# A change to a kernel

A Trainium2 kernel in Tile for eight cores. Each change is traced through the code before it is run; then its result is given, and at the end why.

## The inputs

From the reference program:

~~~python
kernel_name = 'mk_seq_postln_d1_jaxref_r8_814f01'
~~~

The reference program's inputs, by name, type and shape, before any split over the cores:

~~~text
L0_attn_x: bfloat16 [16, 512, 128]
L0_attn_Wq: bfloat16 [128, 1024]
L0_attn_Wk: bfloat16 [128, 1024]
L0_attn_Wv: bfloat16 [128, 1024]
L0_attn_Wg: bfloat16 [128, 1024]
L0_attn_Wo: bfloat16 [1024, 128]
L0_ffn_lin0_w: bfloat16 [128, 128]
L0_ffn_lin0_b: bfloat16 [128]
L0_ffn_swi1_w1: bfloat16 [128, 128]
L0_ffn_swi1_b1: bfloat16 [128]
L0_ffn_swi1_w2: bfloat16 [128, 128]
L0_ffn_swi1_b2: bfloat16 [128]
L0_ffn_gate_w: bfloat16 [8, 128]
L0_ffn_exp_w1: bfloat16 [8, 128, 128]
L0_ffn_exp_w3: bfloat16 [8, 128, 128]
L0_ffn_exp_w2: bfloat16 [8, 128, 128]
L0_ffn_sh_w1: bfloat16 [128, 256]
L0_ffn_sh_w3: bfloat16 [128, 256]
L0_ffn_sh_w2: bfloat16 [256, 128]
L0_ffn_lin1_w: bfloat16 [128, 128]
L0_ffn_lin1_b: bfloat16 [128]
L0_ffn_swi2_w1: bfloat16 [128, 128]
L0_ffn_swi2_b1: bfloat16 [128]
L0_ffn_swi2_w2: bfloat16 [128, 128]
L0_ffn_swi2_b2: bfloat16 [128]
~~~

## The kernel

This version passes the check below.

~~~python
import numpy as np
import ml_dtypes
import concourse.bass as bass
from concourse import mybir
BF = mybir.dt.bfloat16
FH = mybir.dt.float16
F32 = mybir.dt.float32
U16 = mybir.dt.uint16
ALU = mybir.AluOpType
AF = mybir.ActivationFunctionType
T = 512
D = 128
H = 8
G = 4
NC = 4
NE = 8
CORES = ("core_a", "core_b", "hbm")
LOW = (1, 2, 4, 8, 16)
def input_shard_spec():
    return {"L0_attn_x": (CORES, None, None)}
def _tables():
    p = np.arange(128)
    ident = np.eye(128, dtype=np.float32)
    place = np.zeros((128, 4, 128), np.float32)
    for j in range(4):
        place[32 * j:32 * j + 32, j, 32 * j:32 * j + 32] = np.eye(32)
    diag = np.tile(np.eye(32, dtype=np.float32), (4, 1))
    bf = np.concatenate([ident, place.reshape(128, 512), diag], axis=1).astype(ml_dtypes.bfloat16)
    masks = np.zeros((128, len(LOW), 16), np.uint16)
    s = p % 32
    for li, h in enumerate(LOW):
        for j in range(16):
            blk = j // h
            masks[:, li, j] = (s // (2 * h) == blk) & (s % (2 * h) < h)
    return bf, masks.reshape(128, -1)
def kernel(tc, ins, outs):
    nc = tc.nc
    out = outs[0]
    V, S, P, Y = nc.vector, nc.scalar, nc.gpsimd, nc.sync
    MM = nc.tensor.matmul
    tab_bf, tab_m = _tables()
    d_bf = nc.inline_tensor(tab_bf, name="tab_bf")
    d_m = nc.inline_tensor(tab_m, name="tab_m")
    from contextlib import ExitStack
    with ExitStack() as es:
        es.enter_context(tc.block(name="body", schedule_with_timeline_sim=True))
        cp = es.enter_context(tc.sbuf_pool(name="const", bufs=1))
        wp = es.enter_context(tc.sbuf_pool(name="work", bufs=2))
        pp = es.enter_context(tc.psum_pool(name="ps", bufs=2))
        xt = cp.tile([128, 2, NC, D], BF, name="xt")
        xin = ins["L0_attn_x"]
        def load_x(s):
            Y.dma_start(out=xt[:, s], in_=xin[s].rearrange("(c p) d -> p c d", p=128))
        load_x(0)
        tb = cp.tile([128, 128 + 512 + 32], BF, name="tb")
        S.dma_start(out=tb[:], in_=d_bf[:, :])
        mk = cp.tile([128, len(LOW), 16], U16, name="mk")
        ident = tb[:, 0:128]
        place = tb[:, 128:640].rearrange("p (j m) -> p j m", j=4)
        dmask = tb[:, 640:672]
        def load(name, eng, shape=None, pat=None, **kw):
            ap = ins[name]
            if pat:
                src = ap.rearrange(pat, **kw)
            else:
                src = ap[tuple(slice(None) for _ in ap.shape)]
            t = cp.tile(list(src.shape), BF, name="w_" + name)
            eng.dma_start(out=t[:], in_=src)
            return t
        wk = load("L0_attn_Wk", Y)
        wq = load("L0_attn_Wq", S)
        wg = load("L0_attn_Wg", Y)
        S.dma_start(out=mk[:].rearrange("p l j -> p (l j)"), in_=d_m[:, :])
        load_x(1)
        wv = load("L0_attn_Wv", Y)
        wo = load("L0_attn_Wo", S, pat="(h v) d -> v h d", v=128)
        lin0 = load("L0_ffn_lin0_w", Y)
        s1w1 = load("L0_ffn_swi1_w1", Y)
        s1w2 = load("L0_ffn_swi1_w2", Y)
        gw = load("L0_ffn_gate_w", Y)
        ew1 = load("L0_ffn_exp_w1", Y, pat="e d h -> d e h")
        ew3 = load("L0_ffn_exp_w3", Y, pat="e d h -> d e h")
        ew2 = load("L0_ffn_exp_w2", Y, pat="e h d -> h e d")
        shw1 = load("L0_ffn_sh_w1", Y)
        shw3 = load("L0_ffn_sh_w3", Y)
        shw2 = load("L0_ffn_sh_w2", Y, pat="(a h) d -> h a d", h=128)
        lin1 = load("L0_ffn_lin1_w", Y)
        s2w1 = load("L0_ffn_swi2_w1", Y)
        s2w2 = load("L0_ffn_swi2_w2", Y)
        bcol = cp.tile([128, 4], BF, name="bcol")
        for i, n in enumerate(("lin0_b", "swi1_b1", "swi1_b2", "lin1_b")):
            Y.dma_start(out=bcol[:, i:i + 1], in_=ins["L0_ffn_" + n].rearrange("(p o) -> p o", o=1))
        brow = cp.tile([1, 2, D], BF, name="brow")
        for i, n in enumerate(("swi2_b1", "swi2_b2")):
            Y.dma_start(out=brow[:, i, :], in_=ins["L0_ffn_" + n].rearrange("(o d) -> o d", o=1))
        ones = cp.tile([128, 128], BF, name="ones")
        V.memset(ones[:], 1.0)
        mhalf = cp.tile([128, 32], F32, name="mhalf")
        V.memset(mhalf[:], -0.5)
        bcf = cp.tile([128, 4], F32, name="bcf")
        S.activation(bcf[:, 0:1], mhalf[:, 0:1], AF.Sigmoid)
        xT = cp.tile([128, 2, T], BF, name="xT")
        def transpose_x(s):
            tp = pp.tile([128, T], BF, name="tp", tag="low", bufs=2)
            for c in range(NC):
                nc.tensor.transpose(tp[:, c * 128:(c + 1) * 128], xt[:, s, c, :], ident)
            V.tensor_copy(xT[:, s, :], tp[:])
        transpose_x(0)
        wvo = cp.tile([128, H, D], BF, name="wvo")
        def make_wvo():
            wvT = cp.tile([128, H, D], BF, name="wvT")
            for hh in range(2):
                tp = pp.tile([128, T], BF, name="tp", tag="low", bufs=2)
                for j in range(4):
                    h = hh * 4 + j
                    nc.tensor.transpose(tp[:, j * 128:(j + 1) * 128], wv[:, h * 128:(h + 1) * 128], ident)
                V.tensor_copy(wvT[:, hh * 4:hh * 4 + 4, :].rearrange("p h d -> p (h d)"), tp[:])
            for hh in range(2):
                ps = pp.tile([128, 4, D], F32, name="wvops", tag="A", bufs=2)
                for j in range(4):
                    MM(ps[:, j, :], wvT[:, hh * 4 + j, :], wo[:, hh * 4 + j, :], start=True, stop=True)
                V.tensor_copy(wvo[:, hh * 4:hh * 4 + 4, :], ps[:])
        def project(s, gr, st, first):
            q = wp.tile([128, T, G], BF, name="q", bufs=4)
            k = wp.tile([128, T, G], BF, name="k", bufs=4)
            al = wp.tile([128, T, G], FH, name="al", bufs=4)
            sqk = wp.tile([128, T, G], BF, name="sqk", bufs=3)
            sqq = wp.tile([128, T, G], BF, name="sqq", bufs=3)
            st.update(q=q, k=k, al=al, sqk=sqk, sqq=sqq)
            n = 0
            todo = [(k, wk, AF.Copy), (q, wq, AF.Copy), (al, wg, AF.Sigmoid)]
            if not first:
                todo = todo[2:] + todo[:2]
            for dst, w, f in todo:
                for j in range(G):
                    tag = "A" if first and n % 2 else "proj"
                    n += 1
                    ps = pp.tile([128, T], F32, name="proj", tag=tag, bufs=2)
                    h = gr * G + j
                    MM(ps[:], w[:, h * 128:(h + 1) * 128], xT[:, s, :], start=True, stop=True)
                    if first and dst is k:
                        V.tensor_copy(dst[:, :, j], ps[:])
                    else:
                        S.activation(dst[:, :, j], ps[:], f)
                        if not first and dst is not al:
                            S.activation((sqk if dst is k else sqq)[:, :, j], ps[:], AF.Square)
                    if j % 2:
                        yield
        def norms(st, x):
            sq = st["sq" + x]
            ps = pp.tile([128, NC, G], F32, name="ssps", tag="low", bufs=2)
            for c in range(NC):
                for g in range(G):
                    MM(ps[:, c, g:g + 1], sq[:, c * 128:(c + 1) * 128, g], ones[:, 0:1], start=True, stop=True)
            ss = wp.tile([128, NC, G], F32, name="ss" + x)
            V.tensor_scalar(ss[:], ps[:], 1e-24, None, ALU.max)
            r = wp.tile([128, NC, G], F32, name="r" + x)
            P.tensor_tensor(r[:].rearrange("p c g -> p (c g)"), ss[:].rearrange("p c g -> p (c g)"), mhalf[:, 0:NC * G], ALU.pow)
            st["r" + x] = r
        def obank(name, c, tags=("o", "proj")):
            tag = tags[c % 2]
            return pp.tile([128, G, D], F32, name=name, tag=tag, bufs=1 if tag == "o" else 2)
        def values(s, gr, st):
            v = wp.tile([128, NC, G, D], BF, name="v")
            st["v"] = v
            r = st["rk"]
            for c in range(NC):
                ps = obank("vps", c, ("o", "proj") if st["first"] else ("A", "A"))
                MM(ps[:], xT[:, s, c * 128:(c + 1) * 128], wvo[:, gr * G:(gr + 1) * G, :], start=True, stop=True)
                if c % 2:
                    for g in range(G):
                        S.activation(v[:, c, g, :], ps[:, g, :], AF.Copy, scale=r[:, c, g:g + 1])
                else:
                    V.tensor_tensor(v[:, c], ps[:], r[:, c, :].unsqueeze(2).to_broadcast([128, G, D]), ALU.mult)
                yield
        def attend(st):
            q, k, al = st["q"], st["k"], st["al"]
            Q = wp.tile([128, T, G], BF, name="Q")
            pw = {1: al}
            for h in (2, 4, 8, 16, 32, 64, 128):
                pw[h] = wp.tile([128, T // h, G], FH, name="P%d" % h)
            ad = wp.tile([128, G, NC, 32], BF, name="ad")
            A = wp.tile([128, G, NC, 128], BF, name="A")
            off = wp.tile([128, G, 6, 128], BF, name="off")
            st.update(A=A, off=off)
            V.tensor_tensor(Q[:], q[:], al[:], ALU.mult)
            for h in (1, 2, 4, 8, 16, 32, 64):
                Pe = pw[h][:].rearrange("p (n two) g -> p n two g", two=2)
                P.tensor_tensor(pw[2 * h][:], Pe[:, :, 0, :], Pe[:, :, 1, :], ALU.mult)
            ps = pp.tile([128, G, NC, 32], F32, name="low0", tag="low", bufs=2)
            for g in range(G):
                for c in range(NC):
                    for j in range(4):
                        t0 = c * 128 + 32 * j
                        MM(ps[32 * j:32 * j + 32, g, c, :], k[:, t0:t0 + 32, g], q[:, t0:t0 + 32, g], start=True, stop=True,
                           tile_position=(0, 32 * j))
            V.tensor_tensor(ad[:].rearrange("p g c j -> p (g c) j"), ps[:].rearrange("p g c j -> p (g c) j"),
                            dmask.unsqueeze(1).to_broadcast([128, G * NC, 32]), ALU.mult)
            yield
            def up(h):
                Pe = pw[h][:].rearrange("p (n two) g -> p n two g", two=2)
                n = T // (2 * h)
                Qv = Q[:].rearrange("p (n two h) g -> p n two h g", two=2, h=h)
                Kv = k[:].rearrange("p (n two h) g -> p n two h g", two=2, h=h)
                q0 = {64: 1, 128: 1}.get(h, 0)
                k1 = {64: 3, 128: 1}.get(h, n)
                if h == 1:
                    V.tensor_tensor(Qv[:, :, 1, 0, :], Qv[:, :, 1, 0, :], Pe[:, :, 0, :], ALU.mult)
                    V.tensor_tensor(Kv[:, :, 0, 0, :], Kv[:, :, 0, 0, :], Pe[:, :, 1, :], ALU.mult)
                else:
                    V.tensor_tensor(Qv[:, q0:, 1, :, :], Qv[:, q0:, 1, :, :],
                                    Pe[:, q0:, 0, :].unsqueeze(2).to_broadcast([128, n - q0, h, G]), ALU.mult)
                    kp = P if h >= 32 and not st.get("lead") else V
                    kp.tensor_tensor(Kv[:, :k1, 0, :, :], Kv[:, :k1, 0, :, :],
                                    Pe[:, :k1, 1, :].unsqueeze(2).to_broadcast([128, k1, h, G]), ALU.mult)
            if st["first"]:
                S.activation(st["sqq"][:].rearrange("p t g -> p (t g)"), q[:].rearrange("p t g -> p (t g)"), AF.Square)
            for li, h in enumerate(LOW):
                ps = pp.tile([128, G, NC, 16], F32, name="low", tag="low", bufs=2)
                for g in range(G):
                    for c in range(NC):
                        for j in range(4):
                            t0 = c * 128 + 32 * j
                            rhs = Q[:, t0:t0 + 32, g].rearrange("p (n two h) -> p n two h", two=2, h=h)[:, :, 1, :]
                            MM(ps[32 * j:32 * j + 32, g, c, :], k[:, t0:t0 + 32, g], rhs, start=True, stop=True,
                               tile_position=(0, 32 * j))
                n = 16 // h
                adv = ad[:].rearrange("p g c (n two h) -> p (g c) n two h", two=2, h=h)[:, :, :, 1, :]
                V.copy_predicated(
                    adv,
                    mk[:, li, :].rearrange("p (n h) -> p n h", h=h).unsqueeze(1).to_broadcast([128, G * NC, n, h]),
                    ps[:].rearrange("p g c (n h) -> p (g c) n h", h=h))
                up(h)
                if h == 2:
                    norms(st, "k")
                if h == 8:
                    norms(st, "q")
                yield
            dg = []
            for g in range(G):
                ps = pp.tile([128, NC, 128], F32, name="Aps", tag="A", bufs=2)
                for j in range(4):
                    MM(ps[:, :, 32 * j:32 * j + 32], place[:, j, :], ad[:, g], start=(j == 0), stop=True, skip_group_check=True)
                dg.append(ps)
                for c in range(NC):
                    for b in (0, 64):
                        t0 = c * 128 + b
                        MM(ps[b:b + 32, c, b + 32:b + 64], k[:, t0:t0 + 32, g], Q[:, t0 + 32:t0 + 64, g], start=False, stop=True,
                           tile_position=(0, b), skip_group_check=True)
                S.activation(A[:, g], ps[:], AF.Copy)
            up(32)
            yield
            for g2 in range(2):
                ps = pp.tile([128, 2, NC, 64], F32, name="A64", tag="A", bufs=2)
                for gg in range(2):
                    g = g2 * 2 + gg
                    for c in range(NC):
                        t0 = c * 128
                        MM(ps[0:64, gg, c, :], k[:, t0:t0 + 64, g], Q[:, t0 + 64:t0 + 128, g], start=True, stop=True)
                S.activation(A[0:64, 2 * g2:2 * g2 + 2, :, 64:128], ps[0:64], AF.Copy)
            up(64)
            yield
            for g2 in range(2):
                ps = pp.tile([128, 2, 2, 128], F32, name="o128", tag="A", bufs=2)
                for gg in range(2):
                    g = g2 * 2 + gg
                    for b in range(2):
                        t0 = b * 256
                        MM(ps[:, gg, b, :], k[:, t0:t0 + 128, g], Q[:, t0 + 128:t0 + 256, g], start=True, stop=True)
                S.activation(off[:, 2 * g2:2 * g2 + 2, 0:2, :], ps[:], AF.Copy)
            up(128)
            yield
            for g in range(G):
                ps = pp.tile([128, 2, 256], F32, name="o256", tag="A", bufs=2)
                for b in range(2):
                    MM(ps[:, b, :], k[:, b * 128:(b + 1) * 128, g], Q[:, 256:512, g], start=True, stop=True)
                S.activation(off[:, g, 2:6, :].rearrange("p b t -> p (b t)"), ps[:].rearrange("p b t -> p (b t)"), AF.Copy)
            yield
        OFF = {(0, 1): 0, (2, 3): 1, (0, 2): 2, (0, 3): 3, (1, 2): 4, (1, 3): 5}
        def outputs(st, res, c0, c1, tags):
            A, off, v, r = st["A"], st["off"], st["v"], st["rq"]
            for c in range(c0, c1):
                ps = obank("ops", c, tags)
                for g in range(G):
                    for i in range(c + 1):
                        lhsT = A[:, g, c, :] if i == c else off[:, g, OFF[(i, c)], :]
                        MM(ps[:, g, :], lhsT, v[:, i, g, :], start=(i == 0), stop=(i == c))
                ob = wp.tile([128, G, D], BF, name="ob", bufs=5)
                V.tensor_tensor(ob[:], ps[:], r[:, c, :].unsqueeze(2).to_broadcast([128, G, D]), ALU.mult)
                for g in range(G):
                    MM(res[:, c, :], ident, ob[:, g, :], start=False, stop=True, skip_group_check=True)
                yield
        def layernorm(src, dst, n, on_act):
            st = wp.tile([128, NC, 6], F32, name="st", bufs=3)
            mv = wp.tile([128, NC, 2], F32, name="mv", bufs=3)
            for c in range(n):
                V.bn_stats(st[:, c, :], src[:, c, :])
            for c in range(n):
                V.bn_aggr(mv[:, c, :], st[:, c, :])
            ve = wp.tile([128, NC], F32, name="ve", bufs=3)
            V.tensor_scalar(ve[:, 0:n], mv[:, 0:n, 1], 1e-5, None, ALU.add)
            rs = wp.tile([128, NC], F32, name="rs", bufs=3)
            P.tensor_tensor(rs[:, 0:n], ve[:, 0:n], mhalf[:, 0:n], ALU.pow)
            if on_act:
                nm = wp.tile([128, NC], F32, name="nm", bufs=3)
                V.scalar_tensor_tensor(nm[:, 0:n], mv[:, 0:n, 0], -1.0, rs[:, 0:n], ALU.mult, ALU.mult)
            for c in range(n):
                if on_act:
                    S.activation(dst[:, c, :], src[:, c, :], AF.Identity, bias=nm[:, c:c + 1], scale=rs[:, c:c + 1])
                else:
                    V.tensor_scalar(dst[:, c, :], src[:, c, :], mv[:, c, 0:1], rs[:, c:c + 1], ALU.subtract, ALU.mult)
        gwT = cp.tile([128, NE], BF, name="gwT")
        def ffn(x1, n, tags, pool_sc, key):
            N = n * 128
            tb2, tb1, tby = tags
            nb = dict(proj=2, low=2, A=2, o=1, res=1)
            def p2():
                if n <= 2:
                    t = pp.tile([128, 2, N], F32, name="fp2", tag=tb2, bufs=nb[tb2])
                    return t[:, 0, :], t[:, 1, :]
                return [pp.tile([128, N], F32, name="fps%d" % i, tag=tb2, bufs=nb[tb2])[:] for i in range(2)]
            def p1(dt=F32):
                return pp.tile([128, N], dt, name="fp1", tag=tb1, bufs=nb[tb1])
            def wt(name, bufs=2, dt=BF):
                return wp.tile([128, T], dt, name=name, bufs=bufs)[:, 0:N]
            tp = p1(BF)
            for c in range(n):
                nc.tensor.transpose(tp[:, c * 128:(c + 1) * 128], x1[:, c, :], ident)
            x1T = wt("x1T")
            V.tensor_copy(x1T, tp[:])
            a = p1()
            MM(a[:], lin0[:], x1T, start=True, stop=True)
            h0 = wt("h0")
            S.activation(h0, a[:], AF.Identity, bias=bcf[:, 0:1])
            a = p2()
            MM(a[0], s1w1[:], h0, start=True, stop=True)
            MM(a[1], s1w2[:], h0, start=True, stop=True)
            sl = wt("sl", 5)
            S.activation(sl, a[0], AF.Silu, bias=bcf[:, 1:2])
            h1 = wt("h1")
            V.scalar_tensor_tensor(h1, a[1], bcf[:, 2:3], sl, ALU.add, ALU.mult)
            yield
            lg = pp.tile([128, n, NE], F32, name="lg", tag=tb1, bufs=nb[tb1])
            for c in range(n):
                MM(lg[:, c, :], h1[:, c * 128:(c + 1) * 128], gwT[:], start=True, stop=True)
            rt = lambda name, w=NE, dt=F32: wp.tile([128, NC, w], dt, name=name)[:, 0:n, :]
            lgs = rt("lgs")
            V.tensor_copy(lgs, lg[:])
            m8 = rt("m8")
            for c in range(n):
                V.max(m8[:, c, :], lgs[:, c, :])
            dl = rt("dl")
            V.tensor_tensor(dl, lgs, m8[:, :, 0:1].to_broadcast([128, n, NE]), ALU.subtract)
            th = rt("th")
            S.activation(th, dl, AF.Tanh, scale=0.5)
            keep = rt("keep")
            V.tensor_tensor(keep, lgs, m8[:, :, 3:4].to_broadcast([128, n, NE]), ALU.is_ge)
            den = rt("den")
            V.tensor_scalar(den, th, -1.0, 1.0, ALU.mult, ALU.add)
            V.reciprocal(den, den)
            ex = rt("ex")
            V.scalar_tensor_tensor(ex, th, 1.0, den, ALU.add, ALU.mult)
            V.tensor_tensor(ex, ex, keep, ALU.mult)
            sm = wp.tile([128, NC], F32, name="sm")[:, 0:n]
            V.tensor_reduce(sm, ex, mybir.AxisListType.X, ALU.add)
            rc = wp.tile([128, NC], F32, name="rc")[:, 0:n]
            V.reciprocal(rc, sm)
            cw = rt("cw", NE, BF)
            V.tensor_tensor(cw, ex, rc.unsqueeze(2).to_broadcast([128, n, NE]), ALU.mult)
            yield
            y = pp.tile([128, N], F32, name="y", tag=tby, bufs=nb[tby])
            order = [NE, NE + 1] + list(range(NE))
            for k, e in enumerate(order):
                a = p2()
                if e < NE:
                    MM(a[0], ew1[:, e, :], h1, start=True, stop=True)
                    MM(a[1], ew3[:, e, :], h1, start=True, stop=True)
                    w2 = ew2[:, e, :]
                else:
                    b = e - NE
                    MM(a[0], shw1[:, b * 128:(b + 1) * 128], h1, start=True, stop=True)
                    MM(a[1], shw3[:, b * 128:(b + 1) * 128], h1, start=True, stop=True)
                    w2 = shw2[:, b, :]
                sl = wt("sl", 5)
                S.activation(sl, a[0], AF.Silu)
                if e < NE:
                    cb = p1()
                    for c in range(n):
                        MM(cb[:, c * 128:(c + 1) * 128], cw[:, c, e:e + 1].to_broadcast([128, 128]), ident, start=True, stop=True)
                    cs = wt("cs", 4)
                    S.activation(cs, cb[:], AF.Copy)
                m = wt("m", 4)
                V.tensor_tensor(m, a[1], sl, ALU.mult)
                if e < NE:
                    sc = wt("sc", 4)
                    (P if pool_sc(e) else V).tensor_tensor(sc, cs, m, ALU.mult)
                    m = sc
                MM(y[:], w2, m, start=(k == 0), stop=(k == NE + 1))
                yield
            yb = wt("yb")
            S.activation(yb, y[:], AF.Copy)
            a = p1()
            MM(a[:], lin1[:], yb, start=True, stop=True)
            h2 = wt("h2")
            S.activation(h2, a[:], AF.Identity, bias=bcf[:, 3:4])
            a = p2()
            h2v = h2.rearrange("d (p c) -> d p c", c=n)
            x1v = x1T.rearrange("d (p c) -> d p c", c=n)
            for b, w in ((0, s2w1), (1, s2w2)):
                MM(a[b], ones[0:1, :], brow[:, b, :].unsqueeze(1).to_broadcast([1, n, D]), start=True, stop=True, skip_group_check=True)
                for c in range(n):
                    MM(a[b][:, c * 128:(c + 1) * 128], h2v[:, :, c], w[:], start=False, stop=True, skip_group_check=True)
            sl = wt("sl", 5)
            S.activation(sl, a[0], AF.Silu)
            pr = wt("pr")
            V.tensor_tensor(pr, a[1], sl, ALU.mult)
            xr = pp.tile([128, n, D], F32, name="xr", tag=tby, bufs=nb[tby])
            for c in range(n):
                MM(xr[:, c, :], x1v[:, :, c], ident, start=True, stop=True, skip_group_check=True)
            MM(xr[:].rearrange("p c d -> p (c d)"), ident, pr, start=False, stop=True, skip_group_check=True)
            layernorm(xr, fin[key].rearrange("p (c d) -> p c d", d=D), n, False)
            yield
        PARTS = ((0, 0, 4), (1, 0, 2), (1, 2, 2))
        every = [cp.tile([128, 8, n * D], BF, name="every%d" % i) for i, (_, _, n) in enumerate(PARTS)]
        fin = [cp.tile([128, n * D], BF, name="fin%d" % i)[:] for i, (_, _, n) in enumerate(PARTS)]
        def late_setup():
            transpose_x(1)
            yield
            make_wvo()
            yield
            tp = pp.tile([128, T], BF, name="tp", tag="low", bufs=2)
            nc.tensor.transpose(tp[:, 0:NE], gw[:], ident[0:NE, 0:NE])
            V.tensor_copy(gwT[:], tp[:, 0:NE])
            V.tensor_copy(bcf[:], bcol[:])
            yield
        def run(*gens):
            gens = list(gens)
            while gens:
                for g in list(gens):
                    if next(g, gens) is gens:
                        gens.remove(g)
        def chain(*parts):
            for p in parts:
                yield from p()
        def prep(s, gr, st, first=False):
            yield from project(s, gr, st, first)
            if first:
                V.tensor_tensor(st["sqk"][:], st["k"][:], st["k"][:], ALU.mult)
            yield
        def attn(s, gr, st):
            yield from attend(st)
            yield from values(s, gr, st)
        def start_res(s, tag, bufs):
            res = pp.tile([128, NC, D], F32, name="res", tag=tag, bufs=bufs)
            MM(res[:].rearrange("p c d -> p (c d)"), ident, xt[:, s].rearrange("p c d -> p (c d)"), start=True, stop=True,
               skip_group_check=True)
            return res
        def outs_ln(res, sts, c0, c1, x1, tags):
            for a in zip(*[outputs(st, res, c0, c1, tags) for st in sts]):
                yield
            layernorm(res[:, c0:c1], x1[:], c1 - c0, True)
            yield
        def new_x1(n):
            return wp.tile([128, NC, D], BF, name="x1", bufs=3)[:, 0:n, :]
        def send(i):
            s, c0, n = PARTS[i]
            with tc.collective(replica_groups=[list(range(8))], shared_outs=[every[i][:]], sems=1) as cc:
                (recv,) = cc.sems
                cc.remote_dma_broadcast_einops(every[i][:], fin[i], remote_sem=recv, repeat="R p f -> S p R f")
                cc.wait_inc(recv, 16, acquire=[every[i][:]])
            ov = out.rearrange("(r two) (c0 p c) d -> two c0 p r (c d)", two=2, p=128, c=n)[s, c0 // n]
            for hh, eng in ((0, Y), (1, S)):
                eng.dma_start(out=ov[:, 4 * hh:4 * hh + 4], in_=every[i][:, 4 * hh:4 * hh + 4, :])
        sts = [dict(first=i < 2, lead=i == 0) for i in range(4)]
        def steps(gen, n):
            for _ in range(n):
                if next(gen, gen) is gen:
                    return
                yield
        HALF = 5
        at = [attn(i // 2, i % 2, sts[i]) for i in range(4)]
        run(prep(0, 0, sts[0], True))
        run(steps(at[0], HALF), prep(0, 1, sts[1], True))
        run(late_setup())
        run(at[0], steps(at[1], HALF), prep(1, 0, sts[2]))
        run(at[1], steps(at[2], HALF), prep(1, 1, sts[3]))
        res0 = start_res(0, "res", 1)
        x10 = new_x1(4)
        run(outs_ln(res0, sts[:2], 0, 4, x10, ("o", "proj")))
        run(at[2], at[3])
        res1 = start_res(1, "A", 2)
        xa, xb = new_x1(2), new_x1(2)
        run(outs_ln(res1, sts[2:], 0, 2, xa, ("low", "low")))
        run(outs_ln(res1, sts[2:], 2, 4, xb, ("low", "low")))
        run(ffn(x10, 4, ("proj", "o", "res"), lambda e: True, 0))
        send(0)
        run(ffn(xa, 2, ("low", "A", "res"), lambda e: e % 2, 1),
            ffn(xb, 2, ("proj", "o", "A"), lambda e: e % 2, 2))
        send(1)
        send(2)
~~~

## The check

Each version is built for the chip and then run in the instruction-level simulator with its race detector on. The run must end, and the outputs must be finite and agree with the reference within bounds. A version can fail by a data race, a semaphore race, a deadlock, NaN or inf, wrong values, a read of memory that it has not written, or a refusal by the build. The simulator fills memory that was never written with NaN and refuses most reads of bytes that still belong to an earlier tile. Tile gives a tile its slot at its first write; tiles of one tag take their slots in the order in which the code first writes them, while other ready work may be reordered; a deadlock over slots is found when the kernel is built.

## Change 1, to the kernel above

~~~diff
--- before.py
+++ after.py
@@ -424,8 +424,6 @@
         every = [cp.tile([128, 8, n * D], BF, name="every%d" % i) for i, (_, _, n) in enumerate(PARTS)]
         fin = [cp.tile([128, n * D], BF, name="fin%d" % i)[:] for i, (_, _, n) in enumerate(PARTS)]
         def late_setup():
-            transpose_x(1)
-            yield
             make_wvo()
             yield
             tp = pp.tile([128, T], BF, name="tp", tag="low", bufs=2)
@@ -462,6 +460,9 @@
             yield
         def new_x1(n):
             return wp.tile([128, NC, D], BF, name="x1", bufs=3)[:, 0:n, :]
+        def tx1():
+            transpose_x(1)
+            yield
         def send(i):
             s, c0, n = PARTS[i]
             with tc.collective(replica_groups=[list(range(8))], shared_outs=[every[i][:]], sems=1) as cc:
@@ -480,10 +481,10 @@
         HALF = 5
         at = [attn(i // 2, i % 2, sts[i]) for i in range(4)]
         run(prep(0, 0, sts[0], True))
-        run(steps(at[0], HALF), prep(0, 1, sts[1], True))
+        run(steps(at[0], HALF), chain(lambda: prep(0, 1, sts[1], True), tx1, lambda: prep(1, 0, sts[2])))
         run(late_setup())
-        run(at[0], steps(at[1], HALF), prep(1, 0, sts[2]))
-        run(at[1], steps(at[2], HALF), prep(1, 1, sts[3]))
+        run(at[0], steps(at[1], HALF), prep(1, 1, sts[3]))
+        run(at[1], steps(at[2], HALF))
         res0 = start_res(0, "res", 1)
         x10 = new_x1(4)
         run(outs_ln(res0, sts[:2], 0, 4, x10, ("o", "proj")))
~~~

### Trace

1. The diff, hunk by hunk.
 - `late_setup` loses `transpose_x(1)` and its yield. This touches a `tp` tile of PSUM tag "low" and `xT[:, 1]`.
 - A generator `tx1` is added, with the same call and one yield.
 - Run 2 now pairs `steps(at[0], HALF)` with a chain of `prep(0,1)`, `tx1` and `prep(1,0)`. This touches q, k, al, sqk, sqq and PSUM tags "A" and "proj".
 - Run 4 swaps `prep(1,0)` for `prep(1,1)`, and run 5 loses its prep.

2. Names and generator mechanics. `chain` does `yield from p()`. Both lambdas return generators, and `tx1` is itself a generator function defined before `run(...)` is called. `prep(0,1)` yields 6 times in `project` (three weights, at j=1 and j=3) and once at its end, so 7. `tx1` yields once, and `prep(1,0)` 7 times. `steps` stops after 5. From round 6 the chain runs alone. Every part is consumed.

3. Does anything read `xT[:, 1]` before it is written? Its readers are `project(1, ...)` and `values(1, ...)`. The first is now `prep(1,0)` in rounds 9 to 15 of run 2. `V.tensor_copy(xT[:, s, :], tp[:])` with s=1 is traced in round 8. Its source `xt[:, 1]` comes from `load_x(1)`, traced among the weight loads. So the writer precedes each reader in code, and Tile's access tracking makes the matmul wait for the copy.

4. Does the moved `tp` meet a blocked "low" ring (2 slots)? Trips of `at[0]` under HALF=5: low0; h=1; h=2 with `norms(st,"k")`; h=4; h=8 with `norms(st,"q")`. All end by round 5. Each low tile is read by `V.tensor_tensor`, `V.copy_predicated` or `V.tensor_scalar` already traced, so both slots come free. The round 8 `tp` is followed by the two `tp` tiles of `make_wvo`. None of their readers needs a later tile.

5. q, k and al have `bufs=4`, with four `project` calls in total. All four generations own a slot, so the earlier `prep(1,0)` and `prep(1,1)` overwrite nothing.

6. sqk has `bufs=3`. First writes run as follows: sts0 in run 1, sts1 at the end of `prep(0,1)` in round 7, sts2 in `prep(1,0)`, sts3 in run 4. The fourth needs sts0's slot, whose last reader is the h=2 `norms(st,"k")` of `at[0]`, round 3 of run 2. That reader is earlier in code and waits on nothing new.

7. sqq has `bufs=3`, and here the order really changes. For first states it is written by `S.activation(st["sqq"]...)` in `attend`, not in `project`. Sts0's write is round 2 of run 2. Sts2's now comes in `prep(1,0)`, before sts1's. Sts1's comes in the second step of `at[1]` in run 4.
 In run 4, `prep(1,1)` has `todo` in the order al, k, q, so its q squares begin in its fifth step. The order is sts0, sts2, sts1, sts3. Could sts3 be asked for while three are held? Sts0's reader, the h=8 norms, is already traced in run 2. The fourth write takes that slot; no cycle arises.

8. PSUM in the merged rounds. Run 2 uses "A" and "proj" for `prep(0,1)`, "proj" alone for `prep(1,0)`, and "low" for `at[0]`. Each "proj" tile is freed by its own `S.activation` (two reads for k and q, both in the same trip). In run 4, `values` of `at[0]` takes "o" and "proj" alternately beside `prep(1,1)`; each has its drain right behind it. Bank counts stay 2+2+2+1+1 = 8.

9. Does the order of `at[...]` change for the two-slot tiles Q, A, off, ad, v, rk and rq? Run 4 still finishes `at[0]` with half of `at[1]`. Run 5 still finishes `at[1]` with half of `at[2]`. The third `rq` waits for sts0's reader in `outputs`. Its chain there needs `rq`, `A`, `off` and `v` of sts0 and sts1, all complete before, and nothing from sts2. So that wait resolves as other ready work goes ahead.

10. Values. `values(0, 0)` reads `wvo`, written in run 3 before run 4. `k` is edited in place by `up`, but sts1's sqk is taken in `prep` before `at[1]` starts. For sts2 and sts3 the squares come from PSUM. `at[2]` starts in run 5, after `prep(1,0)`; the remainder of `at[2]` and `at[3]` come after `prep(1,1)`. The arithmetic is identical.

11. Weighing. No fault was found. The riskiest access is the fourth sqq tile after the reordering of sts1 and sts2; the h=8 `norms(st, "q")` of `at[0]`, inside HALF steps, closes it. For `xT[:, 1]` the round 8 copy does. The forecast is a pass, with slot pressure as the residual risk.

Verdict before the run: it passes the check (chance of passing: 92 in 100).

### Result

The version passed the check.

## Why change 1 passed

A near version read memory that it had not written, or went out of bounds:

~~~text
concourse.bass_interp.WorkerFailure: Worker process crashed during simulation: 1 (exit code 1), 2 (exit code 1), 3 (exit code 1), 4 (exit code 1), 5 (exit code 1), 6 (exit code 1), 7 (exit code 1), 8 (exit code 1)
Worker 1 raised RuntimeError: Attempt to read data for sbuf tensor xT_161 (id: 32) accessed memory that's uninitialized
(The other workers' errors are in this exception's `raised`, and on stderr.)
~~~

From that version to this one:

~~~diff
--- before.py
+++ after.py
@@ -425,6 +425,4 @@
         fin = [cp.tile([128, n * D], BF, name="fin%d" % i)[:] for i, (_, _, n) in enumerate(PARTS)]
         def late_setup():
-            transpose_x(1)
-            yield
             make_wvo()
             yield
@@ -463,4 +461,7 @@
         def new_x1(n):
             return wp.tile([128, NC, D], BF, name="x1", bufs=3)[:, 0:n, :]
+        def tx1():
+            transpose_x(1)
+            yield
         def send(i):
             s, c0, n = PARTS[i]
@@ -481,5 +482,5 @@
         at = [attn(i // 2, i % 2, sts[i]) for i in range(4)]
         run(prep(0, 0, sts[0], True))
-        run(steps(at[0], HALF), chain(lambda: prep(0, 1, sts[1], True), lambda: prep(1, 0, sts[2])))
+        run(steps(at[0], HALF), chain(lambda: prep(0, 1, sts[1], True), tx1, lambda: prep(1, 0, sts[2])))
         run(late_setup())
         run(at[0], steps(at[1], HALF), prep(1, 1, sts[3]))
~~~

The easiest break is the early `prep(1, 0, sts[2])`. Its `project` reads `xT[:, s, :]` with s=1, and the only writer is `V.tensor_copy(xT[:, s, :], tp[:])` inside `transpose_x(1)`.

The near version left `transpose_x(1)` in `late_setup`, so `run(late_setup())` traced the copy only after run 2 had traced those matmuls. Its message names `xT_161` as "accessed memory that's uninitialized". The lines that differ put `tx1` between the two preps. `prep(0, 1)` takes rounds 1 to 7 of run 2, `tx1` round 8, and `prep(1, 0)` rounds 9 to 15. The copy is therefore traced first.

The deciding rule comes from the code's order and the message: in straight code like this, Tile by itself makes a read wait for a write only if the write was traced before it. Where it was not, the read has no dependence on that write to wait for, even though other ready work may be reordered.

The other moved risk also closes. `sqq` has `bufs=3` and is now first written in the order sts0, sts2, sts1, sts3. The fourth reuses sts0's slot, whose reader is the h=8 `norms(st, "q")` in round 5 of run 2, well before run 4.

On a chip. No chip run of this version is shown, and a pass in the simulator leaves that open.

The trace in hindsight. The forecast was right. Step 3 decided it: `transpose_x(1)` in round 8 precedes the `xT[:, 1]` readers in rounds 9 to 14 (round 15 of `prep(1, 0)` only yields), the order whose absence the near version shows.

Step 8 is false where it says 'Each "proj" tile is freed by its own `S.activation` (two reads for k and q': in `prep(0, 1)`, `first` is True, so k's tiles are drained by `V.tensor_copy(dst[:, :, j], ps[:])` alone, and q's by one activation. Two activations occur only in `prep(1, 0)` and `prep(1, 1)`. Its conclusion stands.

The pass settles the slot doubts of steps 6, 7 and 9 for the build.

To carry over. When a generator is moved earlier in the tracing order, find the traced writer of every slice it reads and move that writer ahead too; then recount the first-write order of each tag with fewer slots than users.
